# A change to a kernel

A Trainium2 kernel in Tile. Each change is traced through the code before it is run; then its result is given, and at the end why.

## The inputs

From the reference program:

~~~python
kernel_name = 'mk_macaron_d2_jaxref_r4_a1a2ec'
~~~

The reference program's inputs, by name, type and shape:

~~~text
L0_attn_x: float32 [8, 512, 256]
L0_attn_Wv: float32 [256, 256]
L0_attn_Wk: float32 [256, 256]
L0_attn_bk: float32 [256]
L0_attn_Wq: float32 [256, 256]
L0_attn_bq: float32 [256]
L0_attn_Wo: float32 [256, 256]
L0_ffn_w_gate: float32 [704, 256]
L0_ffn_w_up: float32 [704, 256]
L0_ffn_w_down: float32 [256, 704]
L1_attn_wq: float32 [256, 256]
L1_attn_aq: float32 [16, 256]
L1_attn_bq: float32 [256, 16]
L1_attn_wk: float32 [256, 256]
L1_attn_ak: float32 [16, 256]
L1_attn_bk: float32 [256, 16]
L1_attn_wv: float32 [256, 256]
L1_attn_av: float32 [16, 256]
L1_attn_bv: float32 [256, 16]
L1_attn_wo: float32 [256, 256]
L1_attn_ao: float32 [16, 256]
L1_attn_bo: float32 [256, 16]
L1_ffn_gamma_x: float32 [256]
L1_ffn_gamma_slot: float32 [256]
L1_ffn_slot_embeds: float32 [8, 128, 256]
L1_ffn_w1: float32 [256, 1024]
L1_ffn_w2: float32 [1024, 256]
~~~

## The kernel

This version passes the check below. Parts that the changes do not touch are left out, as marked.

~~~python
from contextlib import ExitStack
import numpy as np
import concourse.bacc as bacc
import concourse.bass as bass
import concourse.tile as tile
from concourse import mybir
from concourse._compat import with_exitstack
from concourse.bass_utils import run_bass_kernel_spmd
from concourse.masks import make_identity
FP = mybir.dt.float32
BF = mybir.dt.bfloat16
I32 = mybir.dt.int32
AF = mybir.ActivationFunctionType
ALU = mybir.AluOpType
AX = mybir.AxisListType
PSUM = bass.MemoryType.PSUM
P = 128
D = 256
KD = D // P
S = 512
NT = S // P
FF = 704
FH = FF // 2
NFC = (FF + P - 1) // P
HEADS = 16
HD = D // HEADS
HPT = P // HD
RANK = 16
SLOTS = 1024
NS = SLOTS // P
HID = 1024
NH = HID // P
DECAY = 0.99
LN_EPS = 1e-5
NORM_EPS = 1e-12
QBLK = 16
SHRINK = 1.0 - 2.0**-22
ROUND = 1.5 * 2.0**22
EXPONENT = 0x7F800000
WIDE = 5
NARROW = 6
XBUFS = 4
HIDS = 2
SLACK = 0.3
SHARE = {"front": 1.0, "back": 0.9, "experts": 1.15}
BEHIND = 60.0
class Meter:
    LOADS = {AF.Exp: "exp", AF.Gelu: "gelu", AF.Silu: "silu", AF.Sigmoid: "sigmoid"}
    HOP = 0.12
    HOLE = 0.3
    def __init__(self, nc):
        self._nc = nc
        self.at = dict.fromkeys(("PE", "DVE", "ACT", "POOL", "SP"), 0.0)
        self._written, self._used = {}, {}
        self._table, self._mode = None, None
        self.end = 0.0
        self.kept, self.fill = None, None
        self.tensor = _Engine(self, "PE", nc.tensor)
        self.vector = _Engine(self, "DVE", nc.vector)
        self.scalar = _Engine(self, "ACT", nc.scalar)
        self.gpsimd = _Engine(self, "POOL", nc.gpsimd)
        self.sync = _Engine(self, "SP", nc.sync)
    def used(self, name):
        return self._used.get(name, 0.0)
    @staticmethod
    def _pieces(x):
        pitch, free = x.ap[0][0], x.ap[1:]
        first = x.offset % pitch if pitch else x.offset
        last = first + sum(s * (n - 1) for s, n in free)
        return [(x.tensor.name, k) for k in range(first // 512, last // 512 + 1)]
    def begins(self, engine, aps):
        at = self.at[engine]
        for x in aps:
            for k in self._pieces(x):
                who, t = self._written.get(k, (engine, 0.0))
                at = max(at, t if who == engine else t + self.HOP)
        for k in self._pieces(aps[0]):
            who, t = self._used.get(k, (engine, 0.0))
            at = max(at, t if who == engine else t + self.HOP)
        return at
    def emit(self, engine, op, call, args, kwargs):
        aps = [x for x in (*args, *kwargs.values()) if isinstance(x, bass.AP)]
        if engine == "DVE" and self.fill:
            while self.begins(engine, aps) > self.at[engine] + self.HOLE and self.fill():
                pass
        at = self.begins(engine, aps) + self.cost(engine, op, args, kwargs, aps)
        self.at[engine] = self.end = at
        for k in self._pieces(aps[0]):
            self._written[k] = (engine, at)
        for x in aps:
            for k in self._pieces(x):
                self._used[k] = (engine, at)
            self._used[x.tensor.name] = at
        call(*args, **kwargs)
    def flush(self):
        kept, self.kept = self.kept, None
        for x in kept or ():
            self.emit(*x)
    def cost(self, engine, op, args, kwargs, aps):
        if engine == "SP":
            return 0.1
        n = max(int(np.prod(x.shape[1:])) for x in aps[:2]) / 1e3
        if engine == "PE":
            if op == "transpose":
                mode, took = None, 0.11
            else:
                out, lhs, rhs = aps[:3]
                n = int(np.prod(out.shape[1:])) / 1e3
                if rhs.dtype == BF:
                    mode, took = None, 0.05 + 0.42 * n
                else:
                    tiled = min(lhs.shape[0], lhs.shape[1]) <= 32
                    mode = lhs.shape if tiled else None
                    took = (1.67 * n + (0.2 if lhs.shape[0] <= 32 else 0.03)) / 4 if tiled else max(1.67 * n, 0.107)
            took += 0.12 * (mode != self._mode)
            self._mode = mode
            return took
        if engine == "ACT":
            func = self.LOADS.get(args[2] if op == "activation" else None)
            swap = 1.3 if func and func != self._table else 0.0
            self._table = func or self._table
            return swap + 0.17 + 0.85 * n
        if engine == "DVE":
            if op == "reciprocal":
                return 0.1 + 8.0 * n
            return 0.06 + 1.2 * n
        return (1.0 if kwargs.get("op") == ALU.pow else 0.4) + 2.1 * n
class _Engine:
    def __init__(self, meter, name, engine):
        self._meter, self._name, self._engine = meter, name, engine
    def __getattr__(self, op):
        call = getattr(self._engine, op)
        def emit(*args, **kwargs):
            m = self._meter
            if self._name == "PE" and m.kept:
                m.flush()
                m.kept = []
            if self._name != "PE" and m.kept is not None:
                m.kept.append((self._name, op, call, args, kwargs))
            else:
                m.emit(self._name, op, call, args, kwargs)
        return emit
class Lane:
    def __init__(self, name):
        self.name = name
        self.units = []
        self.gen = None
        self.banks, self.needs, self.token = "", (), False
        self.later = []
        self.spent = 0.0
@with_exitstack
def macaron(ctx: ExitStack, tc: tile.TileContext, a: dict, out: bass.AP):
    nc = Meter(tc.nc)
    B = out.shape[0]
    const = ctx.enter_context(tc.tile_pool(name="const", bufs=1))
    xres = ctx.enter_context(tc.tile_pool(name="xres", bufs=1))
    small = ctx.enter_context(tc.tile_pool(name="small", bufs=6))
    psum = ctx.enter_context(tc.tile_pool(name="psum", bufs=1, space=PSUM))
    slab = ctx.enter_context(tc.tile_pool(name="slab", bufs=1))
    ctx.enter_context(tc.manual_schedule())
    W = D + 1
    free = {"p": [0.0] * 3, "o": [0.0] * 2}
    taken = []
    def take(kind, name, shape, keep):
        free[kind].pop(0)
        if not keep:
            taken.append((kind, name))
        return psum.tile(shape, FP, tag=kind, name=name, bufs=3 if kind == "p" else 2)
    def pair(name):
        return take("p", name, [P, 2, 512], False)
    def one(name, keep=False):
        return take("o", name, [P, 512], keep)
    def drop(name):
        taken.append(("o", name))
    def settle():
        for kind, name in taken:
            free[kind].append(nc.used(name))
            free[kind].sort()
        taken.clear()
    def wide(lane, name, *shape):
        return shaped(slab.tile([P, 1104], FP, tag=f"wide_{lane.name}", name=name, bufs=WIDE), shape)
    def narrow(lane, name, *shape):
        return shaped(slab.tile([P, 512], FP, tag=f"narrow_{lane.name}", name=name, bufs=NARROW), shape)
    def shaped(t, shape):
        n = int(np.prod(shape))
        if len(shape) == 1:
            return t[:, :n]
        if len(shape) == 2:
            return t[:, :n].rearrange("p (a b) -> p a b", b=shape[1])
        return t[:, :n].rearrange("p (a b c) -> p a b c", b=shape[1], c=shape[2])
    xs = {}
    def load_x(b):
        xs[b] = xres.tile([P, NT, D], FP, tag="x", name=f"x{b}", bufs=XBUFS)
        nc.sync.dma_start(out=xs[b], in_=a["L0_attn_x"][b].rearrange("(c p) d -> p c d", p=P))
    def store_x(b):
        nc.sync.dma_start(out=out[b].rearrange("(c p) d -> p c d", p=P), in_=xs.pop(b))
    def weight(name, shape, src, pool=const):
        t = pool.tile(shape, FP, tag=name, name=name)
        nc.sync.dma_start(out=t, in_=src)
        return t
    def rows(src):
        return src.rearrange("(c p) d -> p c d", p=P)
    ident = const.tile([P, P], FP, tag="ident", name="ident")
    make_identity(tc.nc, ident)
    identb = const.tile([P, P], BF, tag="identb", name="identb")
    nc.vector.tensor_copy(identb, ident)
    causalb = const.tile([P, 2, P], BF, tag="causalb", name="causalb")
    causalTb = const.tile([P, 2, P], BF, tag="causalTb", name="causalTb")
    for t, step, cm in ((causalb, -1, 1), (causalTb, 1, -1)):
        nc.gpsimd.memset(t, 0.0)
        nc.gpsimd.affine_select(
            out=t, in_=t, pattern=[[0, 2], [step, P]], compare_op=ALU.is_ge, fill=-1e30, base=0, channel_multiplier=cm
        )
    neghalf = const.tile([P, NS], FP, tag="neghalf", name="neghalf")
    nc.gpsimd.memset(neghalf, -0.5)
    nmx = []
    for u in range(2):
        t = const.tile([P, NT, P], FP, tag=f"nmx{u}", name=f"nmx{u}")
        nc.gpsimd.memset(t, 0.0)
        nmx.append(t)
    def power(src, n, name):
        r = small.tile([P, NS], FP, tag="power", name=name)
        nc.gpsimd.tensor_tensor(out=r[:, :n], in0=src, in1=neghalf[:, :n], op=ALU.pow)
        return r[:, :n]
    ys, numbers = {}, []
    def normalise(lane, b, tiles, unit):
        mixes = unit == "dispatch"
        ys.setdefault(b, {})
        numbers.append(b)
        nm = f"{unit[:3]}_{b}_{len(numbers)}"
        if mixes and not ys[b]:
            ys[b]["all"] = wide(lane, f"y_{nm}", NT, W)
            nc.gpsimd.memset(ys[b]["all"][:, :, D:], 1.0)
        for t in tiles:
            if mixes:
                ys[b][t] = ys[b]["all"][:, t, :D]
            elif unit == "ffn":
                y = narrow(lane, f"y_{nm}_{t}", 2, D)
                ys[b][t], ys[b]["room", t] = y[:, 0, :], y[:, 1, :]
            elif t % 2 == 0:
                y = narrow(lane, f"y_{nm}_{t}", 2, D)
                ys[b][t], ys[b][t + 1] = y[:, 0, :], y[:, 1, :]
        n = len(tiles)
        st = small.tile([P, NT, 6], FP, tag="st", name=f"st_{nm}")
        mv = small.tile([P, NT, 2], FP, tag="mv", name=f"mv_{nm}")
        cs = small.tile([P, NT], FP, tag="cs", name=f"cs_{nm}")
        scale = []
        def moments():
            for k, t in enumerate(tiles):
                nc.vector.bn_stats(out=st[:, k, :], in_=xs[b][:, t, :])
                nc.vector.bn_aggr(out=mv[:, k, :], in_=st[:, k, :])
            nc.vector.tensor_scalar(cs[:, :n], mv[:, :n, 1], LN_EPS, None, ALU.add)
            scale.append(power(cs[:, :n], n, f"rstd_{nm}"))
        def norm():
            rstd = scale.pop()
            nsq = small.tile([P, NT], FP, tag="nsq", name=f"nsq_{nm}")[:, :n]
            nc.vector.tensor_tensor(nsq, rstd, rstd, ALU.mult)
            nc.vector.tensor_tensor(nsq, nsq, mv[:, :n, 1], ALU.mult)
            nc.vector.tensor_scalar(nsq, nsq, float(D), NORM_EPS**2, ALU.mult, ALU.max)
            rn = power(nsq, n, f"rn_{nm}")
            c = small.tile([P, NT], FP, tag="c", name=f"c_{nm}")[:, :n]
            nc.vector.scalar_tensor_tensor(c, rstd, float(D) ** 0.5, rn, ALU.mult, ALU.mult)
            scale.append(c)
        def rows_of_tile(k, t, y):
            nc.vector.tensor_scalar(
                y, xs[b][:, t, :], mv[:, k, 0:1], scale[0][:, k : k + 1], ALU.subtract, ALU.mult
            )
        lane.later.append((None, moments))
        if mixes:
            lane.later.append((None, norm))
        for k, t in enumerate(tiles):
            ys[b].setdefault("tokens", []).append(("y", nm, t))
            lane.later.append((("y", nm, t), lambda k=k, t=t, y=ys[b][t]: rows_of_tile(k, t, y)))
    def enter(lane, b, unit):
        yield "", (), None
        for t in range(0, NT, 2):
            normalise(lane, b, (t, t + 1), unit)
    def columns(lane, src, name):
        ps = pair(f"tr_{name}")
        for c in range(NT):
            for d in range(KD):
                nc.tensor.transpose(ps[:, d, c * P : (c + 1) * P], src[c][:, d * P : (d + 1) * P], ident)
        dst = wide(lane, f"yT_{name}", KD, S)
        nc.scalar.copy(dst, ps)
        return dst
    def quantise_steps(v, room, n, name, pool=small, bufs=2):
        v3 = v.rearrange("p (n k) -> p n k", k=QBLK)
        t = {}
        def largest():
            for kind in ("amax", "scale", "rec"):
                t[kind] = pool.tile([P, n], FP, tag=f"{kind}{n}", name=f"{kind}_{name}", bufs=bufs)
            nc.vector.tensor_reduce(t["amax"], v3, AX.X, ALU.max, apply_absolute_value=True)
        def scales():
            nc.vector.tensor_scalar(t["scale"], t["amax"], 1.0 / 6.0, 1e-12, ALU.mult, ALU.max)
            nc.vector.reciprocal(t["rec"], t["scale"])
            nc.vector.tensor_scalar(t["rec"], t["rec"], SHRINK, None, ALU.mult)
        def times(kind):
            nc.vector.tensor_tensor(v3, v3, t[kind].unsqueeze(2).to_broadcast([P, n, QBLK]), ALU.mult)
        def grid(v, e):
            nc.vector.tensor_scalar(e.bitcast(I32), v.bitcast(I32), EXPONENT, None, ALU.bitwise_and)
            nc.vector.tensor_scalar(e, e, 1.0, None, ALU.max)
        def rounded(v, e, to):
            nc.vector.scalar_tensor_tensor(v, e, to, v, ALU.mult, ALU.add)
        steps = [largest, scales, lambda: times("rec")]
        size = room().shape[-1]
        for k in range(0, n * QBLK, size):
            part, e = v[:, k : k + size], room()
            steps.append(lambda part=part, e=e: grid(part, e))
            for to in (ROUND, -ROUND):
                steps.append(lambda part=part, e=e, to=to: rounded(part, e, to))
        return steps + [lambda: times("scale")]
    def run(steps):
        for step in steps:
            step()
    def put_off(lane, steps, token):
        lane.later += [(None, step) for step in steps[:-1]] + [(token, steps[-1])]
    def project(dst, yT, w, o):
        for d in range(KD):
            nc.tensor.matmul(dst, w[:, d, o * P : (o + 1) * P], yT[:, d, :], start=(d == 0), stop=(d == KD - 1))
    def project_tokens(dst, yT, w, tiles=range(NT)):
        for t in tiles:
            for d in range(KD):
                nc.tensor.matmul(
                    dst[:, t // 2, (t % 2) * D : (t % 2 + 1) * D],
                    yT[:, d, t * P : (t + 1) * P],
                    w[:, d, :],
                    start=(d == 0),
                    stop=(d == KD - 1),
                )
    def tokens(ps):
        return ps.rearrange("p u (c d) -> p (u c) d", c=2)
    w_in = const.tile([P, KD, 2 * FF], FP, tag="w_in", name="w_in")
    w_dn = const.tile([P, NFC, D], FP, tag="w_dn", name="w_dn")
    seT = const.tile([P, KD, SLOTS], FP, tag="seT", name="seT")
    w1g = const.tile([P, KD, HID], FP, tag="w1g", name="w1g")
    Wvo = const.tile([P, KD, D], FP, tag="Wvo", name="Wvo")
    dec = const.tile([P, S], FP, tag="dec", name="dec")
    half = const.tile([P, 2], FP, tag="half", name="half")
    mark = const.tile([P, 2], FP, tag="mark", name="mark")
    unmark = const.tile([P, 2], FP, tag="unmark", name="unmark")
    lora = {n: const.tile([P, KD, D], FP, tag=f"eff{n}", name=f"eff{n}") for n in "qkvo"}
    wt = {}
    def ffn_weights(prep):
        nw = 2 * FF // P
        full, rest = FF // P, FF % P
        gu = prep.tile([P, nw, D], FP, tag="gu", name="gu")
        wg, wu = a["L0_ffn_w_gate"], a["L0_ffn_w_up"]
        nc.sync.dma_start(out=gu[:, :full, :], in_=rows(wg[: full * P]))
        nc.sync.dma_start(out=gu[:rest, full, :], in_=wg[full * P :])
        nc.sync.dma_start(out=gu[rest:, full, :], in_=wu[: P - rest])
        nc.sync.dma_start(out=gu[:, full + 1 :, :], in_=rows(wu[P - rest :]))
        load_x(0)
        load_x(1)
        e = prep.tile([P, nw * D], FP, tag="e", name="e_gu")
        for c0 in range(0, nw, NT):
            n = min(NT, nw - c0)
            part = gu[:, c0 : c0 + n, :]
            flat = part.rearrange("p c d -> p (c d)")
            run(quantise_steps(flat, lambda: e[:, c0 * D : (c0 + n) * D], n * D // QBLK, f"gu_{c0}", prep, 1))
            ps = pair(f"gut_{c0}")
            for d in range(KD):
                for c in range(n):
                    nc.tensor.transpose(ps[:, d, c * P : (c + 1) * P], part[:, c, d * P : (d + 1) * P], ident)
            nc.scalar.copy(w_in[:, :, c0 * P : (c0 + n) * P], ps[:, :, : n * P])
            settle()
    def other_weights(lane, prep):
        dn = prep.tile([P, KD, FF], FP, tag="dn", name="dn")
        nc.sync.dma_start(out=dn, in_=rows(a["L0_ffn_w_down"]))
        e = prep.tile([P, 2 * FF * KD], FP, tag="e", name="e_dn")
        put_off(
            lane,
            quantise_steps(dn.rearrange("p c d -> p (c d)"), lambda: e[:, : KD * FF], KD * FF // QBLK, "dn", prep, 1),
            ("w", "dnq"),
        )
        wt["q"] = weight("Wq", [P, KD, D], rows(a["L0_attn_Wq"]))
        wt["k"] = weight("Wk", [P, KD, D], rows(a["L0_attn_Wk"]))
        Wv = weight("Wv", [P, KD, D], rows(a["L0_attn_Wv"]), prep)
        Wo = weight("Wo", [P, KD, D], rows(a["L0_attn_Wo"]), prep)
        wt["bq"] = weight("bq", [P, KD], a["L0_attn_bq"].rearrange("(c p) -> p c", p=P))
        wt["bk"] = weight("bk", [P, KD], a["L0_attn_bk"].rearrange("(c p) -> p c", p=P))
        nc.sync.dma_start(out=dec[:, :P], in_=a["decay_T"])
        dec0 = weight("dec0", [P, P], a["decay_first"], prep)
        decl = weight("decl", [P, 1], a["decay_last"], prep)
        hmask = weight("hmask", [P, HPT], a["head_mask"], prep)
        gx = weight("gx", [P, KD], a["L1_ffn_gamma_x"].rearrange("(c p) -> p c", p=P), prep)
        gs = weight("gs", [P, KD], a["L1_ffn_gamma_slot"].rearrange("(c p) -> p c", p=P), prep)
        nc.sync.dma_start(out=w1g, in_=rows(a["L1_ffn_w1"]))
        se = weight("se", [P, NS, D], a["L1_ffn_slot_embeds"].rearrange("c p d -> p c d"), prep)
        wt["2"] = weight("w2", [P, NH, D], rows(a["L1_ffn_w2"]))
        yield "o", (), ("w", "dec")
        WvT = prep.tile([P, KD, D], FP, tag="WvT", name="WvT")
        ps = one("tr_wv")
        for d in range(KD):
            for c in range(KD):
                nc.tensor.transpose(
                    ps[:, d * D + c * P : d * D + (c + 1) * P], Wv[:, c, d * P : (d + 1) * P], ident
                )
        nc.scalar.copy(WvT, ps.rearrange("p (c d) -> p c d", c=KD))
        for n in range(1, NT):
            nc.vector.tensor_scalar(
# ... lines 401 to 403 left out
        ps = one("wvo")
# ... lines 405 to 414 left out
        for c0 in (0, 4):
            yield "p", (("w", "dnq"),), ("w", "dn", c0)
            ps = pair(f"dnt_{c0}")
            for c in range(c0, min(c0 + 4, NFC)):
                k = min(P, FF - c * P)
                for d in range(KD):
                    at = ps[:k, c // 2 % 2, (c % 2) * D + d * P : (c % 2) * D + (d + 1) * P]
                    nc.tensor.transpose(at, dn[:, d, c * P : c * P + k], ident)
            for c in range(c0, min(c0 + 4, NFC)):
                k = min(P, FF - c * P)
                nc.scalar.copy(w_dn[:k, c, :], ps[:k, c // 2 % 2, (c % 2) * D : (c % 2 + 1) * D])
        nc.vector.tensor_reduce(half, hmask.rearrange("p (r u) -> p u r", u=2), AX.X, ALU.add)
        id3 = ident.rearrange("p (r f) -> p f r", f=32)
        for u in range(2):
            nc.vector.tensor_reduce(mark[:, u : u + 1], id3[:, HD * (1 - u), :], AX.X, ALU.add)
        nc.vector.tensor_scalar(unmark, mark, -1.0, 1.0, ALU.mult, ALU.add)
        for n in "qkvo":
            wT = prep.tile([P, KD, D], FP, tag="wT", name=f"wT_{n}", bufs=2)
            nc.sync.dma_start(out=wT, in_=rows(a[f"L1_attn_w{n}"]))
            la = prep.tile([RANK, D], FP, tag="la", name=f"la_{n}")
            nc.sync.dma_start(out=la, in_=a[f"L1_attn_a{n}"])
            lb = prep.tile([RANK, D], FP, tag="lb", name=f"lb_{n}")
# ... lines 437 to 441 left out
            nc.vector.scalar_tensor_tensor(
                lora[n], ps.rearrange("p (c d) -> p c d", c=KD), 1.0 / RANK, wT, ALU.mult, ALU.add
            )
        yield "", (), None
        gxs = prep.tile([P, KD], FP, tag="gxs", name="gxs")
# ... lines 447 to 449 left out
        ss = prep.tile([P, NS], FP, tag="ss", name="ss")
        sq = prep.tile([P, D], FP, tag="sq", name="sq")
        for c in range(NS):
            nc.scalar.activation(sq, se[:, c, :], AF.Square, accum_out=ss[:, c : c + 1])
        nc.vector.tensor_scalar(ss, ss, NORM_EPS**2, None, ALU.max)
        rn = power(ss, NS, "rn_se")
        yield "", (), None
        for c in range(NS):
# ... lines 458 to 460 left out
        for h in range(NS // NT):
            for d in range(KD):
                yield "o", (), None
                ps = one(f"se_{h}_{d}")
                for c in range(NT):
                    nc.tensor.transpose(
                        ps[:, c * P : (c + 1) * P], se[:, h * NT + c, d * P : (d + 1) * P], ident
                    )
                nc.vector.tensor_scalar(seT[:, d, h * S : (h + 1) * S], ps, gxs[:, d : d + 1], None, ALU.mult)
    def ffn(lane, b, tag, after):
        nm = f"f{tag}_{b}"
        y = ys.pop(b)
        yTs, hs, hTs = {}, {}, {}
        def rows_quantised(t):
            put_off(lane, quantise_steps(y[t], lambda: y["room", t], D // QBLK, f"x_{nm}_{t}"), ("x", nm, t))
        def rows_turned(t):
            ps = one(f"tr_{nm}_{t}")
            for d in range(KD):
                nc.tensor.transpose(ps[:, d * P : (d + 1) * P], y[t][:, d * P : (d + 1) * P], ident)
            yTs[t] = y["room", t].rearrange("p (d t) -> p d t", d=KD)
            nc.scalar.copy(yTs[t], ps[:, : KD * P].rearrange("p (d t) -> p d t", d=KD))
        def gate_up(t, f):
            if f == 0:
                hs[t] = wide(lane, f"h_{nm}_{t}", 3, FH)
            h = hs[t][:, f, :]
            ps = pair(f"gu_{nm}_{t}_{f}")
            for u in range(2):
                for d in range(KD):
                    nc.tensor.matmul(
                        ps[:, u, :FH],
                        yTs[t][:, d, :],
                        w_in[:, d, u * FF + f * FH : u * FF + (f + 1) * FH],
                        start=(d == 0),
                        stop=(d == KD - 1),
                    )
            nc.scalar.activation(h, ps[:, 0, :FH], AF.Silu)
            nc.vector.tensor_tensor(h, h, ps[:, 1, :FH], ALU.mult)
            if f:
                flat = hs[t].rearrange("p u n -> p (u n)")
                put_off(lane, quantise_steps(flat[:, :FF], lambda: flat[:, FF:], FF // QBLK, f"h_{nm}_{t}"), ("h", nm, t))
        def hidden_turned(t):
            h = hs.pop(t)[:, :2, :].rearrange("p u n -> p (u n)")
            ps = pair(f"hTp_{nm}_{t}")
            for f in range(NFC):
                k = min(P, FF - f * P)
                nc.tensor.transpose(ps[:k, f // 4, (f % 4) * P : (f % 4 + 1) * P], h[:, f * P : f * P + k], ident)
            hTs[t] = hT = wide(lane, f"hT_{nm}_{t}", NFC, P)
            flat = ps.rearrange("p u (c t) -> p (u c) t", c=4)
            nc.scalar.copy(hT[:, : NFC - 1, :], flat[:, : NFC - 1, :])
            k = FF - (NFC - 1) * P
            nc.scalar.copy(hT[:k, NFC - 1, :], flat[:k, NFC - 1, :])
        def down(t):
            hT = hTs.pop(t)
            ps = one(f"dn_{nm}_{t}")
            for f in range(NFC):
                k = min(P, FF - f * P)
                nc.tensor.matmul(ps[:, :D], hT[:k, f, :], w_dn[:k, f, :], start=(f == 0), stop=(f == NFC - 1))
            xv = xs[b][:, t, :]
            nc.vector.scalar_tensor_tensor(xv, ps[:, :D], 0.5, xv, ALU.mult, ALU.add)
            normalise(lane, b, (t,), after)
        for t in range(2):
            rows_quantised(t)
        for s in range(NT + 3):
            if s < NT:
                yield "o", (("x", nm, s),), ("T", nm, s)
                rows_turned(s)
                for f in range(2):
                    yield "p", (("T", nm, s),), None
                    gate_up(s, f)
                if s + 2 < NT:
                    rows_quantised(s + 2)
            if 0 <= s - 2 < NT:
                yield "p", (("h", nm, s - 2),), ("H", nm, s - 2)
                hidden_turned(s - 2)
            if 0 <= s - 3 < NT:
                yield "o", (("H", nm, s - 3), ("w", "dn", 0), ("w", "dn", 4)), None
                down(s - 3)
    def retention(lane, b, after):
        nm = f"r_{b}"
        y = ys.pop(b)
        yield "p", tuple(y["tokens"]), ("yT", nm)
        yT = columns(lane, y, nm)
# ... lines 543 to 552 left out
        ps = pair(f"v_{nm}")
# ... lines 554 to 557 left out
        for g in range(2):
# ... lines 559 to 572 left out
            for c in range(2):
                j = 2 * g + c
                w = S - j * P
                if j == 2:
                    room = narrow(lane, f"aT_{nm}_{g}", S)
                aT[j] = room[:, c * 2 * P : c * 2 * P + w] if g else narrow(lane, f"aT_{nm}_{g}_{c}", w)
                nc.vector.tensor_tensor(aT[j], ps[:, c, :w], dec[:, :w], ALU.mult)
        for g in range(NT // 2):
# ... lines 581 to 591 left out
            xv = xs[b][:, 2 * g : 2 * g + 2, :]
            nc.vector.tensor_tensor(xv, xv, ps.rearrange("p (c d) -> p c d", c=2), ALU.add)
            normalise(lane, b, (2 * g, 2 * g + 1), after)
    NQ = 4
    QS = SLOTS // NQ
    def spread(ps, cols, n):
        for c in range(n):
            nc.tensor.transpose(ps[:, c * P : (c + 1) * P], cols[:, c : c + 1].to_broadcast([P, P]), ident)
    begun, slotted, drained, mixed = [], set(), set(), set()
    held = {}
    def dispatch(lane, b, tag, ep):
        nm = f"m{tag}_{b}"
        begun.append((b, tag))
        y = ys.pop(b)
        yield "p", tuple(y["tokens"]), ("yT", nm)
        yT = columns(lane, y, nm)
        lg = ep.tile([P, NS, S], FP, tag="lg", name=f"lg_{nm}", bufs=2)
        smax = small.tile([P, NS], FP, tag="smax", name=f"smax_{nm}")
        most = small.tile([P, 2, NT], FP, tag="most", name=f"most_{nm}")
        sm, eds = {}, {}
        for h in range(2):
            for g in (2 * h, 2 * h + 1):
# ... lines 614 to 617 left out
                for c in range(2):
                    j = 2 * g + c
                    nc.vector.tensor_scalar(
                        lg[:, j, :], ps[:, c, :], 1.0, None, ALU.mult, ALU.max, accum_out=smax[:, j : j + 1]
                    )
        def maxima(h):
            ps = one(f"sm_{nm}_{h}")
            spread(ps, smax[:, h * NT : (h + 1) * NT], NT)
            sm[h] = narrow(lane, f"sm_{nm}_{h}", S)
            nc.scalar.copy(sm[h], ps)
        def turned(h, g):
            ps = pair(f"l_{nm}_{h}_{g}")
            for c in range(2):
                i = 2 * g + c
                for jj in range(NT):
                    nc.tensor.transpose(
                        ps[:, c, jj * P : (jj + 1) * P], lg[:, h * NT + jj, i * P : (i + 1) * P], ident
                    )
            t = wide(lane, f"ed_{nm}_{h}_{g}", 2, S)
            nc.vector.tensor_tensor(t, ps, sm[h].unsqueeze(1).to_broadcast([P, 2, S]), ALU.subtract)
            nc.vector.tensor_reduce(most[:, h, 2 * g : 2 * g + 2], ps, AX.X, ALU.max, negate=True)
            nc.scalar.activation(t, t, AF.Exp)
            eds[h, g] = t
# ... lines 641 to 647 left out
        yield "o", (("ed", nm, 0, 0), ("ed", nm, 0, 1), ("ed", nm, 1, 0), ("ed", nm, 1, 1)), ("nm", nm)
        nc.vector.tensor_tensor(most[:, 0, :], most[:, 0, :], most[:, 1, :], ALU.min)
        ps = one(f"nm_{nm}")
        spread(ps, most[:, 0, :], NT)
        tm = narrow(lane, f"tm_{nm}", S)
        nc.scalar.copy(tm, ps)
        for h in range(2):
            hs = lg[:, h * NT : (h + 1) * NT, :]
            nc.gpsimd.tensor_tensor(out=hs, in0=hs, in1=tm.unsqueeze(1).to_broadcast([P, NT, S]), op=ALU.add)
        slTs, sls = [], {}
        def slots(q):
# ... lines 659 to 669 left out
            rs = small.tile([P, 2, 1], FP, tag="rs", name=f"rst_{nm}_{q}")
# ... lines 671 to 674 left out
        def slots_turned(q):
            ps = one(f"slT_{nm}_{q}")
            for d in range(KD):
                for c in range(2):
                    nc.tensor.transpose(
                        ps[:, d * QS + c * P : d * QS + (c + 1) * P], sls[q][:, c, d * P : (d + 1) * P], ident
                    )
            slT = ep.tile([P, KD, QS], FP, tag="slT", name=f"slT_{nm}_{q}", bufs=4)
            nc.scalar.copy(slT, ps.rearrange("p (d n) -> p d n", d=KD))
            slTs.append(slT)
# ... lines 685 to 699 left out
    def experts(lane, b, tag, ep):
        nm = f"e{tag}_{b}"
        slTs, lg = held.pop((b, tag))
        proc = ep.tile([P, NS, W], FP, tag="proc", name=f"proc_{nm}")
        nc.gpsimd.memset(proc[:, :, D:], 2.0)
        for q in range(NQ):
            hids = []
            for m in range(NH // 4):
# ... lines 708 to 718 left out
                hid = ep.tile([P, 4, QS], FP, tag="hid", name=f"hid_{nm}_{q}_{m}", bufs=HIDS)
# ... lines 720 to 735 left out
        for i in range(NT):
# ... lines 737 to 742 left out
            rs = small.tile([P, 1], FP, tag="rsc", name=f"rs_{nm}_{i}")
# ... lines 744 to 749 left out
    NG = HPT // 2
    VW = HD + 1
    def attention(lane, b, after):
        nm = f"a_{b}"
# ... lines 754 to 759 left out
        def qk(o):
            ps = pair(f"qk_{nm}_{o}")
            project(ps[:, 0, :], yT, lora["q"], o)
            project(ps[:, 1, :], yT, lora["k"], o)
            for u in range(2):
                q_ = narrow(lane, f"qv_{nm}_{o}_{u}", S)
                k_ = narrow(lane, f"kv_{nm}_{o}_{u}", S)
                nc.scalar.activation(k_, ps[:, 1, :], AF.Identity, scale=unmark[:, u : u + 1], bias=mark[:, u : u + 1])
                nc.vector.tensor_scalar(q_, ps[:, 0, :], half[:, u : u + 1], None, ALU.mult)
                qv[2 * o + u], kv[2 * o + u] = q_, k_
# ... lines 770 to 772 left out
        ps = pair(f"v_{nm}")
# ... lines 774 to 783 left out
        def rows_of(r):
            return slice(32 * r, 32 * (r + 1))
        by_query = (((0, 0), (2, P)), ((3, 0),), ((1, 0),))
        by_key = (((0, 0),), ((1, 0), (3, S - P)), ((2, 0),))
        NK = len(by_key)
        def four(name, lhs, rhs, parts, mask, between=lambda: None):
# ... lines 790 to 798 left out
            for r in range(NG):
                if n == 1:
                    at, m = bank[r][:, first : first + P], mask[:, 0, :]
                else:
                    step = (parts[1][3] - first) // P
                    at, m = bank[r].rearrange("p (c k) -> p c k", k=P)[:, first // P :: step, :], mask
                nc.tensor.matmul(at, identb, m, start=False, stop=True)
            return ps
        def largest(n, k):
            u = n % 2
            parts = []
            for i, c in by_query[k]:
                w = (i + 1) * P
                parts.append((slice(i * P, w), slice(0, w), slice(c, c + w), c + w - P))
            ps = four(f"s_{nm}_{n}_{k}", qv[n], kv[n], parts, causalb)
            for g in range(2):
                for i, c in by_query[k]:
                    cols = nmx[u][:, i, :].rearrange("p (r f) -> p r f", f=32)
                    nc.vector.tensor_reduce(
                        cols[:, 2 * g : 2 * g + 2, HD * (1 - u)],
                        ps[g][:, :, c : c + (i + 1) * P],
                        AX.X,
                        ALU.max,
                        negate=True,
                    )
        def lower(n):
            ps = one(f"mx_{nm}_{n}")
            for i in range(NT):
                nc.tensor.transpose(ps[:, i * P : (i + 1) * P], nmx[n % 2][:, i, :], ident)
            nc.vector.tensor_tensor(qv[n], qv[n], ps, ALU.add)
        def weights(n, k, between=lambda: None):
            parts, end = [], 0
            for j, c in by_key[k]:
                end = c + S - j * P
                parts.append((slice(j * P, (j + 1) * P), slice(j * P, S), slice(c, end), c))
            return four(f"st_{nm}_{n}_{k}", kv[n], qv[n], parts, causalTb, between), end
        def exponentials(n, k, ps, end):
            pT = []
            for g in range(2):
                t = wide(lane, f"pT_{nm}_{n}_{k}_{g}", 2, S)
                nc.scalar.activation(t[:, :, :end], ps[g][:, :, :end], AF.Exp)
                pT.append(t)
            return pT
        def values(n, k, pc, pT):
            o, u = divmod(n, 2)
            for j, c in by_key[k]:
                for r in range(NG):
                    at = (j * HEADS + o * HPT + 2 * r + u) * VW
                    nc.tensor.matmul(
                        pc[rows_of(r), j * P :],
                        va[:, at : at + 32],
                        pT[r // 2][:, r % 2, c : c + S - j * P],
                        start=(j == 0),
                        stop=(k == NK - 1),
                    )
        def tokens_again(n, ctxT):
            o, u = divmod(n, 2)
            ps = one(f"ct_{nm}_{n}")
            for i in range(NT):
                nc.tensor.transpose(ps[:, i * P : (i + 1) * P], ctxT[:, i * P : (i + 1) * P], ident)
            p4 = ps.rearrange("p (i r f) -> p i r f", i=NT, f=32)
            rs = small.tile([P, NT, NG], FP, tag="rs16", name=f"rs_{nm}_{n}")
# ... lines 861 to 868 left out
        N = 2 * KD
# ... lines 870 to 875 left out
        for n in range(N):
            if ctxT is not None:
                yield "o", (("ctx", nm, n - 1),), ("cx", nm, n - 1)
                tokens_again(n - 1, ctxT)
            for k in range(NK):
                if k == 0:
                    yield "ppo", (("q", nm, n), ("v", nm)), ("st", nm, n, k)
                    ps, end = weights(n, k)
                    pc = one(f"c_{nm}_{n}", keep=True)
                else:
                    yield "pp", (("q", nm, n), ("st", nm, n, k - 1)), ("st", nm, n, k)
                    ps, end = weights(n, k, lambda: values(n, k - 1, pc, pT))
                pT = exponentials(n, k, ps, end)
                if n == 1 and k == 0:
# ... lines 890 to 894 left out
            yield "", (("st", nm, n, NK - 1), ("v", nm)), ("ctx", nm, n)
            values(n, NK - 1, pc, pT)
            ctxT = narrow(lane, f"ctx_{nm}_{n}", S)
            nc.scalar.copy(ctxT, pc)
            drop(f"c_{nm}_{n}")
            if n + 1 < N:
# ... lines 901 to 906 left out
        for g in range(NT // 2):
# ... lines 908 to 918 left out
            xv = xs[b][:, 2 * g : 2 * g + 2, :]
            nc.vector.tensor_tensor(xv, xv, ps.rearrange("p (c d) -> p c d", c=2), ALU.add)
            normalise(lane, b, (2 * g, 2 * g + 1), after)
    done = {}
    def emit_later(lane):
        token, step = lane.later.pop(0)
        step()
        if token:
            done[token] = nc.end
    def fill():
        late = [lane for lane in lanes if lane.later]
        if late:
            nc.fill = None
            emit_later(min(late, key=lambda lane: lane.spent))
            nc.fill = fill
        return bool(late)
    def advance(lane):
        while True:
            if lane.gen is None:
                if not lane.units or not lane.units[0][0]():
                    return False
                lane.gen = lane.units.pop(0)[1](lane)
            if lane.token is not False:
                return True
            nxt = next(lane.gen, None)
            if nxt is None:
                lane.gen = None
                continue
            lane.banks, lane.needs, token = nxt
            if lane.banks is None:
                return False
            lane.token = token
            return True
    def begins(lane):
        at = 0.0
        for kind in "po":
            n = lane.banks.count(kind)
            if n > len(free[kind]):
                return None
            if n:
                at = max(at, free[kind][n - 1])
        for t in lane.needs:
            if t not in done:
                return None
            at = max(at, done[t])
        return at + nc.HOP
    def emit(lane):
        busy = nc.at["PE"]
        token, lane.token = lane.token, False
        late, lane.later, nc.kept = lane.later, [], []
        nxt = next(lane.gen, None)
        late, lane.later = lane.later, late
        nc.fill = fill
        nc.flush()
        nc.fill = None
        lane.later += late
        if token:
            done[token] = nc.end
        lane.spent += (nc.at["PE"] - busy) / SHARE[lane.name]
        settle()
        if nxt is None:
            lane.gen = None
        else:
            lane.banks, lane.needs, lane.token = nxt
            if lane.banks is None:
                lane.token = False
    def drive(until=lambda: False):
        while not until():
            live = [lane for lane in lanes if advance(lane)]
            if not live and not any(lane.later for lane in lanes):
                break
            least = min((lane.spent for lane in live), default=0.0)
            for lane in lanes:
                lane.spent = max(lane.spent, least - 30.0) if lane in live else max(lane.spent, least)
            now = nc.at["PE"]
            put_off_ = [lane for lane in lanes if lane.later]
            if put_off_ and nc.at["DVE"] <= now + 0.5:
                emit_later(min(put_off_, key=lambda lane: lane.spent))
                continue
            when = {lane.name: begins(lane) for lane in live}
            able = [lane for lane in live if when[lane.name] is not None]
            ready = [lane for lane in able if when[lane.name] <= now + SLACK]
            if ready:
                emit(min(ready, key=lambda lane: lane.spent))
            elif put_off_ and not (able and min(when[lane.name] for lane in able) <= nc.at["DVE"]):
                emit_later(min(put_off_, key=lambda lane: lane.spent))
            else:
                assert able, [(lane.name, lane.banks, lane.needs) for lane in live]
                emit(min(able, key=lambda lane: when[lane.name]))
    def always():
        return True
    def loading(b):
        def unit(lane):
            yield "", (), None
            load_x(b)
        return unit
    def front(b):
        return [
            (always, lambda lane: enter(lane, b, "ffn")),
            (always, lambda lane: ffn(lane, b, 0, "retention")),
            (always, lambda lane: retention(lane, b, "ffn")),
            (always, lambda lane: ffn(lane, b, 2, "dispatch")),
            (room_to_mix, lambda lane: dispatch(lane, b, 1, ep)),
        ]
    def back(b):
        return [
            (lambda: (b, 1) in mixed, lambda lane: enter(lane, b, "attention")),
            (always, lambda lane: attention(lane, b, "dispatch")),
            (room_to_mix, lambda lane: dispatch(lane, b, 2, ep)),
        ]
    def room_to_mix():
        return len(begun) < len(mixed) + 2
# ... lines 1031 to 1034 left out
    with tc.tile_pool(name="prep", bufs=1) as prep:
        ffn_weights(prep)
        lanes[2].units = [(always, lambda lane: other_weights(lane, prep))]
        drive(lambda: not lanes[2].units and lanes[2].gen is None and not lanes[2].later)
    ep = ctx.enter_context(tc.tile_pool(name="experts", bufs=1))
    for b in range(B):
        if b + 2 < B:
            lanes[0].units.append((lambda b=b: b < 2 or (b - 2, 2) in mixed, loading(b + 2)))
            lanes[0].units += front(b + 2)
        lanes[0 if b == B - 2 else 1].units += back(b)
    lanes[2].units = [
        (lambda n=n: n < len(begun) and begun[n] in slotted, lambda lane, n=n: experts(lane, *begun[n], ep))
# ... lines 1047 to 1049 left out
_TRANSPOSED = [f"L1_attn_{m}{n}" for m in "wb" for n in "qkvo"]
def _constants():
    t = np.arange(P, dtype=np.float64)
    ahead = t[None, :] - t[:, None]
    own = np.arange(P)[:, None] // HD == np.arange(HPT)[None, :]
    return {
        "decay_T": np.where(ahead >= 0, DECAY ** np.maximum(ahead, 0), 0.0),
        "decay_first": np.broadcast_to(DECAY**t, (P, P)),
        "decay_last": (DECAY ** (P - 1 - t) * DECAY)[:, None],
        "head_mask": np.where(own, HD**-0.5, 0.0),
    }
def kernel(**inputs):
    nc = bacc.Bacc("TRN2", target_bir_lowering=False, num_devices=1)
    arrays = {}
    for name, v in inputs.items():
        v = np.asarray(v)
        arrays[name] = np.ascontiguousarray(v.T if name in _TRANSPOSED else v)
    for name, v in _constants().items():
        arrays[name] = np.ascontiguousarray(v, dtype=np.float32)
    args = {
        name: nc.dram_tensor(f"in_{name}", v.shape, mybir.dt.from_np(v.dtype), kind="ExternalInput").ap()
        for name, v in arrays.items()
    }
    out = nc.dram_tensor("out_0", inputs["L0_attn_x"].shape, FP, kind="ExternalOutput").ap()
    with tile.TileContext(nc) as tc:
        macaron(tc, args, out)
    r = run_bass_kernel_spmd(nc, [{f"in_{name}": v for name, v in arrays.items()}], core_ids=[0])
    return r.results[0]["out_0"]
~~~

## The check

Each version is built for the chip and then run in the instruction-level simulator with its race detector on. The run must end, and the outputs must be finite and agree with the reference within bounds. A version can fail by a data race, a semaphore race, a deadlock, NaN or inf, wrong values, a read of memory that it has not written, or a refusal by the build. The simulator fills memory that was never written with NaN and refuses most reads of bytes that still belong to an earlier tile. Tile gives a tile its slot at its first write; tiles of one tag take their slots in the order in which the code first writes them, while other ready work may be reordered; a deadlock over slots is found when the kernel is built.

## Change 1, to the kernel above

~~~diff
--- before.py
+++ after.py
@@ -124,7 +124,7 @@
             if op == "reciprocal":
                 return 0.1 + 8.0 * n
             return 0.06 + 1.2 * n
-        return (1.0 if kwargs.get("op") == ALU.pow else 0.4) + 2.1 * n
+        return (1.0 if ALU.pow in (*args, *kwargs.values()) else 0.4) + 2.1 * n
 class _Engine:
     def __init__(self, meter, name, engine):
         self._meter, self._name, self._engine = meter, name, engine
@@ -159,22 +159,24 @@
     slab = ctx.enter_context(tc.tile_pool(name="slab", bufs=1))
     ctx.enter_context(tc.manual_schedule())
     W = D + 1
-    free = {"p": [0.0] * 3, "o": [0.0] * 2}
-    taken = []
-    def take(kind, name, shape, keep):
-        free[kind].pop(0)
-        if not keep:
-            taken.append((kind, name))
-        return psum.tile(shape, FP, tag=kind, name=name, bufs=3 if kind == "p" else 2)
+    free = {"p": [(0.0, k) for k in range(3)], "o": [(0.0, k) for k in range(2)]}
+    taken, kept = [], {}
+    def take(kind, name, shape, keep=False):
+        slot = free[kind].pop(0)[1]
+        if keep:
+            kept[name] = kind, slot, name
+        else:
+            taken.append((kind, slot, name))
+        return psum.tile(shape, FP, tag=f"{kind}{slot}", name=name, bufs=1)
     def pair(name):
-        return take("p", name, [P, 2, 512], False)
+        return take("p", name, [P, 2, 512])
     def one(name, keep=False):
         return take("o", name, [P, 512], keep)
     def drop(name):
-        taken.append(("o", name))
+        taken.append(kept.pop(name))
     def settle():
-        for kind, name in taken:
-            free[kind].append(nc.used(name))
+        for kind, slot, name in taken:
+            free[kind].append((nc.used(name), slot))
             free[kind].sort()
         taken.clear()
     def wide(lane, name, *shape):
@@ -249,10 +251,10 @@
             for k, t in enumerate(tiles):
                 nc.vector.bn_stats(out=st[:, k, :], in_=xs[b][:, t, :])
                 nc.vector.bn_aggr(out=mv[:, k, :], in_=st[:, k, :])
-            nc.vector.tensor_scalar(cs[:, :n], mv[:, :n, 1], LN_EPS, None, ALU.add)
-            scale.append(power(cs[:, :n], n, f"rstd_{nm}"))
+            nc.gpsimd.tensor_scalar(cs[:, :n], mv[:, :n, 1], LN_EPS, -0.5, ALU.add, ALU.pow)
+            scale.append(cs)
         def norm():
-            rstd = scale.pop()
+            rstd = scale.pop()[:, :n]
             nsq = small.tile([P, NT], FP, tag="nsq", name=f"nsq_{nm}")[:, :n]
             nc.vector.tensor_tensor(nsq, rstd, rstd, ALU.mult)
             nc.vector.tensor_tensor(nsq, nsq, mv[:, :n, 1], ALU.mult)
@@ -364,6 +366,7 @@
             nc.scalar.copy(w_in[:, :, c0 * P : (c0 + n) * P], ps[:, :, : n * P])
             settle()
     def other_weights(lane, prep):
+        nc.gpsimd.memset(w_dn[FF % P :, NFC - 1, :], 0.0)
         dn = prep.tile([P, KD, FF], FP, tag="dn", name="dn")
         nc.sync.dma_start(out=dn, in_=rows(a["L0_ffn_w_down"]))
         e = prep.tile([P, 2 * FF * KD], FP, tag="e", name="e_dn")
@@ -499,22 +502,17 @@
                 flat = hs[t].rearrange("p u n -> p (u n)")
                 put_off(lane, quantise_steps(flat[:, :FF], lambda: flat[:, FF:], FF // QBLK, f"h_{nm}_{t}"), ("h", nm, t))
         def hidden_turned(t):
-            h = hs.pop(t)[:, :2, :].rearrange("p u n -> p (u n)")
+            h = hs.pop(t).rearrange("p u n -> p (u n)")
             ps = pair(f"hTp_{nm}_{t}")
             for f in range(NFC):
-                k = min(P, FF - f * P)
-                nc.tensor.transpose(ps[:k, f // 4, (f % 4) * P : (f % 4 + 1) * P], h[:, f * P : f * P + k], ident)
+                nc.tensor.transpose(ps[:, f // 4, (f % 4) * P : (f % 4 + 1) * P], h[:, f * P : (f + 1) * P], ident)
             hTs[t] = hT = wide(lane, f"hT_{nm}_{t}", NFC, P)
-            flat = ps.rearrange("p u (c t) -> p (u c) t", c=4)
-            nc.scalar.copy(hT[:, : NFC - 1, :], flat[:, : NFC - 1, :])
-            k = FF - (NFC - 1) * P
-            nc.scalar.copy(hT[:k, NFC - 1, :], flat[:k, NFC - 1, :])
+            nc.scalar.copy(hT, ps.rearrange("p u (c t) -> p (u c) t", c=4)[:, :NFC, :])
         def down(t):
             hT = hTs.pop(t)
             ps = one(f"dn_{nm}_{t}")
             for f in range(NFC):
-                k = min(P, FF - f * P)
-                nc.tensor.matmul(ps[:, :D], hT[:k, f, :], w_dn[:k, f, :], start=(f == 0), stop=(f == NFC - 1))
+                nc.tensor.matmul(ps[:, :D], hT[:, f, :], w_dn[:, f, :], start=(f == 0), stop=(f == NFC - 1))
             xv = xs[b][:, t, :]
             nc.vector.scalar_tensor_tensor(xv, ps[:, :D], 0.5, xv, ALU.mult, ALU.add)
             normalise(lane, b, (t,), after)
@@ -956,7 +954,7 @@
             if n > len(free[kind]):
                 return None
             if n:
-                at = max(at, free[kind][n - 1])
+                at = max(at, free[kind][n - 1][0])
         for t in lane.needs:
             if t not in done:
                 return None
~~~

### Trace

1. Hunks in order.
   - `Meter.cost`: pow is detected among args and kwargs; only a modelled time changes.
   - `free`/`taken`/`kept`/`take`/`drop`/`settle`: free lists hold `(time, slot)`; PSUM tags `p` (bufs 3) and `o` (bufs 2) become `p0..p2`, `o0`, `o1` (bufs 1).
   - `moments`/`norm`: the DVE add and Pool tensor pow become one `nc.gpsimd.tensor_scalar`, in place of a `power` tile; `cs` now carries rstd.
   - `other_weights`: Pool memset of `w_dn[64:, 5, :]`.
   - `hidden_turned`/`down`: six full 128-wide chunks, one ACT copy, six K=128 matmuls.
   - `begins`: indexes `[0]` of the tuple.

2. Cost. `ALU.pow in (*args, *kwargs.values())` compares the enum with access patterns, floats, lists and enums. The `power` call still passes `op=ALU.pow` by keyword, so it is still found, and the new call passes it positionally. The result is a float in either case. Modelled times may shift, so the emission order of lanes may shift; step 5 takes that up.

3. PSUM space. `pair` is [P, 2, 512] fp32 = 4096 bytes = 2 banks; three tags at bufs 1 make 6 banks. `one` is 2048 bytes = 1 bank; two tags make 2. The total is 8 of 8 banks, as with 3x2 + 2x1. The Trainium skill's PSUM page gives 8 banks of 2 KiB, so it fits exactly.

4. Can two live tiles share a one-slot tag? First trip: `free["p"]` is [(0,0),(0,1),(0,2)]; `pair("gut_0")` pops slot 0, uses p0 and appends `("p", 0, "gut_0")`. `settle()` runs after the transposes and the copy are emitted, and appends `(used, 0)`. The six `gut` trips each pop and free a slot in this way. In a scheduled unit, `emit` runs `next(lane.gen)`, then `nc.flush()`, and only afterwards `settle()`, so every printed PSUM access of the unit has been issued before its slot can be popped again. A "ppo" unit pops two different p slots and one o slot.
   The kept case: `pc = one(f"c_{nm}_{n}", keep=True)` stores `("o", slot, name)` in `kept`, not in `taken`. It remains out of `free` through all three k trips and `tokens_again`, which takes the other o slot. After `nc.scalar.copy(ctxT, pc)`, `drop` pops the same key and `settle` frees it. The keys match: both are `f"c_{nm}_{n}"`. Thus a new tile's first write waits only for accesses already earlier in program order, and there is no cycle.

5. Do deferred steps hold PSUM past `settle`? `lane.later` contains `moments`, `norm`, `rows_of_tile` and the quantise steps; their printed operands are `xs`, small tiles, slab tiles, `prep` tiles and the const tile `neghalf`, all SBUF. `fill` and `emit_later` therefore cannot take a bank. As for the shifted order: `lane.later` is popped from the front, and `emit` restores it with `lane.later += late` after swapping, so order inside a lane is FIFO. Units are gated by tokens in `done` and by counts in `free`, not by particular times. `begins` reads `free[kind][n - 1][0]`, a float, so `max` is legal. Whether the left-out lines touch `free` or take banks by another route is not visible; the printed helpers are the only visible route.

6. The new Pool instruction. Operands are `cs[:, :n]` and `mv[:, :n, 1]`, both SBUF fp32, so the rule against GpSimd on PSUM is not touched. The arguments follow the order used by the vector calls: out, in, scalar1, scalar2, op0, op1. It gives (var + 1e-5)^-0.5, the same number as the removed pair. ALU.pow already ran on this engine in `power`; the Trainium skill does not list which ALU ops Pool's two-op form accepts. `mv` is written by `bn_aggr` for each k before it, and Tile orders DVE to Pool. On the Pool side each core handles its own 16 partitions in and out, so the skill's GPSIMD warning about cross-core reads does not bite.

7. Shape and lifetime of `cs`. It is [P, 4]. `moments` appends the whole tile; non-mixing users read `scale[0][:, k : k + 1]` with k < n, columns that were written. Mixing users take `scale.pop()[:, :n]`, then append `c`. No unwritten column is read at n = 1, 2. Lifetime now reaches the last `rows_of_tile`. FIFO per lane lets at most one normalise be between `moments` and its last row step, so the two lanes that normalise need 2 of `bufs=6`. The `power` tag loses users, which only relaxes it.

8. Is the extra hidden chunk written? `hs[t]` is 3 x 352 = 1056 columns. Chunk 5 reads 640..767; values end at 703, so 704..767 is the question. Quantise is called with room `flat[:, FF:]` = 704..1055, size 352, with parts at k = 0 and 352. Each `grid` writes all 352 columns of `e`: the exponent bits, then a max with 1.0. Token `("h", nm, t)` is set only on the final `times("scale")`, and `hidden_turned` needs it. So 704..767 holds finite powers of two, never NaN.

9. Transposes. For f = 0..3 the output is half 0, columns 0..511; for f = 4, 5 it is half 1, columns 0..255, each on all 128 partitions. The copy reads `[:, :NFC, :]` = 768 columns, exactly those written, into hT [P, 6, 128] = 768 of 1104. That copy spans two banks, as `columns` does over its pair. Both sides have shape [128, 6, 128].

10. `down`. Chunk 5 now contracts 128 rows: 64 real ones, and rows 64..127 holding powers of two times `w_dn[64:, 5, :]`. FF % P = 704 - 640 = 64, so the memset covers exactly those rows, starting at partition 64, over all 256 columns. The ACT copy for c = 5 writes `w_dn[:64, 5, :]`, disjoint partitions. The products are exactly 0, leaving the sum unchanged. Order: the memset is the generator's first statement, while `down` needs `("w", "dn", 4)`, given by a later yield of that generator; Tile makes TensorE wait for Pool's write. The other chunks had k = 128 already.

11. Weighing. No fault emerged. The riskiest new access is the transpose's read of columns 704..767 and their use in the padded contraction; it is closed by `grid` writing `flat[:, FF:]` and by `nc.gpsimd.memset(w_dn[FF % P :, NFC - 1, :], 0.0)`. Residual risks are the Pool add-then-pow form and left-out bank users under one-slot tags. The forecast is that the version passes.

Verdict before the run: it passes the check (chance of passing: 88 in 100).

### Result

The version was refused by the build.

~~~text
AssertionError: tensor_scalar on nc.gpsimd: op0=add and op1=pow must each be one of bypass, add, subtract, mult, max, min, is_equal, is_gt, is_ge, is_le, is_lt, the Pool engine's TENSOR_SCALAR op set (neuron-cc: NCC_IXCG966 "Instruction engine check failed (Pool)"; a bit-vector op pair is a Vector-engine-only form there, NCC_IBIR766). not_equal and the bit-vector ops run on nc.vector.tensor_scalar; divide, pow, mod and abs_max on neither engine's tensor_scalar
  line 923, in emit_later: step()
  line 254, in moments: nc.gpsimd.tensor_scalar(cs[:, :n], mv[:, :n, 1], LN_EPS, -0.5, ALU.add, ALU.pow)
  line 141, in emit: m.emit(self._name, op, call, args, kwargs)
  line 94, in emit: call(*args, **kwargs)
~~~

## Trying a fix

The build stops in `moments`: on `nc.gpsimd`, `tensor_scalar` takes `op0` and `op1` only from a listed set. The set holds `add` but not `pow`, and the message says that `pow` is in neither engine's `tensor_scalar`. Change 1 replaced a DVE add and the Pool `tensor_tensor` power in `power` with one call that passes `ALU.add, ALU.pow`. The first `moments` step that `emit_later` runs is refused at the call, so no output is computed. Step 6 took the use of `ALU.pow` in `power` as support, but that is another instruction. A repair can take the add from the listed set and the power through `tensor_tensor`. Both can stay on Pool and write `cs`, so `norm` and `rows_of_tile` need no edit. No other printed `nc.gpsimd.tensor_scalar` exists.

~~~diff
--- before.py
+++ after.py
@@ -252,5 +252,6 @@
                 nc.vector.bn_stats(out=st[:, k, :], in_=xs[b][:, t, :])
                 nc.vector.bn_aggr(out=mv[:, k, :], in_=st[:, k, :])
-            nc.gpsimd.tensor_scalar(cs[:, :n], mv[:, :n, 1], LN_EPS, -0.5, ALU.add, ALU.pow)
+            nc.gpsimd.tensor_scalar(cs[:, :n], mv[:, :n, 1], LN_EPS, None, ALU.add)
+            nc.gpsimd.tensor_tensor(out=cs[:, :n], in0=cs[:, :n], in1=neghalf[:, :n], op=ALU.pow)
             scale.append(cs)
         def norm():
~~~

The add is in the listed set, and the power has the form that `power` already uses. `neghalf` holds -0.5 in 8 columns and n is at most 2. The in-place power reads and writes the same partitions on each core, and no tile is added. The risk left is the single-operation form with `None` on Pool, and the one-slot PSUM tags and padded chunk, which the refused build never ran. Neither shows a fault in the printed code. Chance of passing: 86 in 100.

The patched version passed the check.

The pass confirms that Pool takes the add alone and the power as an in-place `tensor_tensor`; the patched version was not run on a chip. It cures the fault for the check. What it gives up is the single instruction: Pool now gets two. The add stays off DVE and `cs` still carries rstd. The PSUM tags and the padded chunk passed along with it, not alone. No other printed line needs mending.

## Why change 1 failed

Whether an engine accepts an ALU operation depends on the instruction that carries it, not on the engine alone. That rule comes from the build's refusal, and from the passing versions, in which Pool takes `pow` by `tensor_tensor`. Before the change `moments` was safe because `power` gave the exponent as the tensor `neghalf` to `nc.gpsimd.tensor_tensor`; the add alone is accepted on either engine, as the passing versions show. The operands' memory and shapes play no part.

On a chip. The build refuses this version, so no program exists and nothing reaches a chip.

The trace in hindsight. Step 6 went wrong. It said "ALU.pow already ran on this engine in `power`" and then left open which ops Pool's two-op form takes, yet stated the result of the call as if it were legal. Legality was carried from `tensor_tensor` to `tensor_scalar` without a check. The printed code held a hint, though no proof: before the change every printed pow went through `power`, with `neghalf` filled with -0.5 only to serve as a tensor exponent. An author free to pass -0.5 as an immediate would hardly need that tile.

Step 4 has two slips. `nw` is 2 * 704 / 128 = 11 and the loop steps by `NT` = 4, so there are three `gut` trips, not six. `tokens_again(n - 1, ctxT)` runs before `pc` of trip n is taken and after the one of trip n - 1 is dropped, so in the printed code it does not run while its own lane's `c_` bank is kept. Neither slip decided this result. Step 11 named the Pool form as a residual risk but still forecast a pass; the patched version passed with the rest of the change in place.

To carry over. When a change moves an ALU op into another instruction of the same engine, such as pow from Pool's `tensor_tensor` to its `tensor_scalar`, check the op against that instruction's own op set. A constant operand tile where an immediate would do is a reason to suspect a restriction.
